# Weight clipping moved from the pool engine to the vector engine, with the weight load, the selector build and the weight transposes rescheduled around it

A Trainium2 kernel in raw Bass, reviewed for correctness before it was run.

## The reference

~~~python
import numpy as np
import jax
import jax.numpy as jnp
def _softmax(x, axis=-1):
    return jax.nn.softmax(x, axis=axis)
def _gelu(x):
    return jax.nn.gelu(x, approximate=True)
def _silu(x):
    return jax.nn.silu(x)
def _sigmoid(x):
    return jax.nn.sigmoid(x)
def _layernorm(x, axis=-1, eps=1e-05):
    m = jnp.mean(x, axis=axis, keepdims=True)
    v = jnp.var(x, axis=axis, keepdims=True)
    return (x - m) / jnp.sqrt(v + eps)
def _scatter_add(tgt, idx, src, axis=0):
    return tgt.at[idx].add(src)
def _segment_sum(src, seg, n):
    return jax.ops.segment_sum(src, seg, n)
kernel_name = 'mk_xattn_ffn_d1_seqx_r8_34cb50'
def setup_inputs(seed: int=0):
    np.random.seed(seed)
    _w = jnp.asarray
    def _rec_inputs():
        import jax
        import jax.numpy as jnp
        _rk = jax.random.key(seed)
        x = 4.136e-05 + 0.9999 * jax.random.normal(jax.random.fold_in(_rk, 1), (4, 256, 256), jnp.float32)
        _lenS = 256 - jax.random.randint(jax.random.fold_in(_rk, 7), (4,), 0, max(1, 256 // 4) + 1, jnp.int32)
        _lenS2 = 256 - jax.random.randint(jax.random.fold_in(_rk, 8), (4,), 0, max(1, 256 // 4) + 1, jnp.int32)
        _ctx_1024P = jax.random.normal(jax.random.fold_in(_rk, 11), (4, 16, 128), jnp.float32)
        _ctx_1024c = jax.random.dirichlet(jax.random.fold_in(_rk, 511), 0.3 * jnp.ones((16,), jnp.float32), (4, 256))
        _ctx_1024t = jnp.einsum('bsk,bkd->bsd', _ctx_1024c, _ctx_1024P)
        _ctx_1024t = _ctx_1024t * jax.lax.rsqrt(jnp.mean(jnp.square(_ctx_1024t)) + 1e-12) * 0.953939
        ctx_1024 = -0.000292821 + 1.00034 * (_ctx_1024t + 0.3 * jax.random.normal(jax.random.fold_in(_rk, 611), (4, 256, 128), jnp.float32))
        return (x, ctx_1024)
    x, ctx_1024 = _rec_inputs()
    def _L0_xattn_setup():
        import jax, jax.numpy as jnp
        import numpy as np
        import math
        B, L, DM = (2, 256, 128)
        DS, DC, EXP = (16, 4, 2)
        DI = EXP * DM
        DR = math.ceil(DM / 16)
        DT_MIN, DT_MAX, DT_FLOOR = (0.001, 0.1, 0.0001)
        def _ssm_forward(hidden_states, z, in_proj_w, conv_w, conv_b, x_proj_w, dt_proj_w, dt_proj_b, A_log, D):
            b = hidden_states.shape[0]
            x = jnp.einsum('ed,bld->bel', in_proj_w, hidden_states)
            xp = jnp.pad(x, ((0, 0), (0, 0), (DC - 1, 0)))
            xc = jax.lax.conv_general_dilated(xp, conv_w[:, None, :], window_strides=(1,), padding='VALID', dimension_numbers=('NCH', 'OIH', 'NCH'), feature_group_count=DI)
            u = jax.nn.silu(xc + conv_b[None, :, None])
            x_dbl = jnp.einsum('ke,bel->bkl', x_proj_w, u)
            dt_lo = x_dbl[:, :DR]
            Bm = x_dbl[:, DR:DR + DS]
            Cm = x_dbl[:, DR + DS:]
            delta = jax.nn.softplus(jnp.einsum('er,brl->bel', dt_proj_w, dt_lo) + dt_proj_b[None, :, None])
            A = -jnp.exp(A_log)
            def step(state, xs):
                d_t, B_t, C_t, u_t = xs
                dA = jnp.exp(d_t[..., None] * A)
                state = state * dA + (d_t * u_t)[..., None] * B_t[:, None, :]
                y_t = jnp.einsum('ben,bn->be', state, C_t)
                return (state, y_t)
            xs = (jnp.moveaxis(delta, -1, 0), jnp.moveaxis(Bm, -1, 0), jnp.moveaxis(Cm, -1, 0), jnp.moveaxis(u, -1, 0))
            state0 = jnp.zeros((b, DI, DS), delta.dtype)
            _, ys = jax.lax.scan(step, state0, xs)
            y = jnp.moveaxis(ys, 0, -1)
            y = y + D[None, :, None] * u
            y = y * jax.nn.silu(z)
            return jnp.swapaxes(y, 1, 2)
        key = jax.random.key(seed)
        ks = jax.random.split(key, 8)
        hidden_states = jax.random.normal(ks[0], (B, L, DM), jnp.float32)
        z = jax.random.normal(ks[1], (B, DI, L), jnp.float32)
        in_proj_w = jax.random.normal(ks[2], (DI, DM), jnp.float32) * DM ** (-0.5)
        conv_w = jax.random.normal(ks[3], (DI, DC), jnp.float32) * DC ** (-0.5)
        conv_b = jnp.zeros((DI,), jnp.float32)
        x_proj_w = jax.random.normal(ks[4], (DR + 2 * DS, DI), jnp.float32) * DI ** (-0.5)
        dt_std = DR ** (-0.5)
        dt_proj_w = jax.random.uniform(ks[5], (DI, DR), jnp.float32, -dt_std, dt_std)
        dt = jnp.exp(jax.random.uniform(ks[6], (DI,), jnp.float32) * (math.log(DT_MAX) - math.log(DT_MIN)) + math.log(DT_MIN))
        dt = jnp.clip(dt, DT_FLOOR)
        dt_proj_b = dt + jnp.log(-jnp.expm1(-dt))
        A_log = jnp.log(jnp.broadcast_to(jnp.arange(1, DS + 1, dtype=jnp.float32), (DI, DS)))
        D = jnp.ones((DI,), jnp.float32)
        return dict(hidden_states=hidden_states, z=z, in_proj_w=in_proj_w, conv_w=conv_w, conv_b=conv_b, x_proj_w=x_proj_w, dt_proj_w=dt_proj_w, dt_proj_b=dt_proj_b, A_log=A_log, D=D)
    _L0_xattn_all = _L0_xattn_setup()
    _L0_xattn_in = {k: v for k, v in _L0_xattn_all.items() if k in ('in_proj_w', 'conv_w', 'conv_b', 'x_proj_w', 'dt_proj_w', 'dt_proj_b', 'A_log', 'D')}
    del _L0_xattn_all
    def _L0_ffn_setup():
        import jax, jax.numpy as jnp
        import numpy as np
        D_MODEL = 256
        HIDDEN = 4 * D_MODEL
        B, S = (2, 512)
        def bit_linear(x, w, b):
            gamma_x = jnp.clip(jnp.max(jnp.abs(x), axis=-1, keepdims=True), 1e-05, None)
            scale_x = 127.0 / gamma_x
            x_dq = jnp.clip(jnp.round(x * scale_x), -128.0, 127.0) / scale_x
            x_ste = x + jax.lax.stop_gradient(x_dq - x)
            gamma_w = jnp.clip(jnp.mean(jnp.abs(w)), 1e-05, None)
            w_dq = jnp.clip(jnp.round(w / gamma_w), -1.0, 1.0) * gamma_w
            w_ste = w + jax.lax.stop_gradient(w_dq - w)
            return jnp.einsum('bsd,hd->bsh', x_ste, w_ste) + b
        key = jax.random.key(seed)
        ks = jax.random.split(key, 7)
        std = 0.02
        return {'x': jax.random.normal(ks[0], (B, S, D_MODEL), dtype=jnp.float32), 'gate_w': jax.random.normal(ks[1], (HIDDEN, D_MODEL), dtype=jnp.float32) * std, 'gate_b': jnp.zeros((HIDDEN,), dtype=jnp.float32), 'val_w': jax.random.normal(ks[2], (HIDDEN, D_MODEL), dtype=jnp.float32) * std, 'val_b': jnp.zeros((HIDDEN,), dtype=jnp.float32), 'out_w': jax.random.normal(ks[3], (D_MODEL, HIDDEN), dtype=jnp.float32) * std, 'out_b': jnp.zeros((D_MODEL,), dtype=jnp.float32)}
    _L0_ffn_all = _L0_ffn_setup()
    _L0_ffn_in = {k: v for k, v in _L0_ffn_all.items() if k in ('gate_w', 'gate_b', 'val_w', 'val_b', 'out_w', 'out_b')}
    del _L0_ffn_all
    return {'x': x, 'ctx_1024': ctx_1024, 'L0_xattn_in_proj_w': _L0_xattn_in['in_proj_w'], 'L0_xattn_conv_w': _L0_xattn_in['conv_w'], 'L0_xattn_conv_b': _L0_xattn_in['conv_b'], 'L0_xattn_x_proj_w': _L0_xattn_in['x_proj_w'], 'L0_xattn_dt_proj_w': _L0_xattn_in['dt_proj_w'], 'L0_xattn_dt_proj_b': _L0_xattn_in['dt_proj_b'], 'L0_xattn_A_log': _L0_xattn_in['A_log'], 'L0_xattn_D': _L0_xattn_in['D'], 'L0_ffn_gate_w': _L0_ffn_in['gate_w'], 'L0_ffn_gate_b': _L0_ffn_in['gate_b'], 'L0_ffn_val_w': _L0_ffn_in['val_w'], 'L0_ffn_val_b': _L0_ffn_in['val_b'], 'L0_ffn_out_w': _L0_ffn_in['out_w'], 'L0_ffn_out_b': _L0_ffn_in['out_b']}
def reference(x, ctx_1024, L0_xattn_in_proj_w, L0_xattn_conv_w, L0_xattn_conv_b, L0_xattn_x_proj_w, L0_xattn_dt_proj_w, L0_xattn_dt_proj_b, L0_xattn_A_log, L0_xattn_D, L0_ffn_gate_w, L0_ffn_gate_b, L0_ffn_val_w, L0_ffn_val_b, L0_ffn_out_w, L0_ffn_out_b):
    import jax
    import jax.numpy as jnp
    def _L0_xattn_ref(hidden_states, z, in_proj_w, conv_w, conv_b, x_proj_w, dt_proj_w, dt_proj_b, A_log, D):
        import jax, jax.numpy as jnp
        import numpy as np
        import math
        B, L, DM = (2, 256, 128)
        DS, DC, EXP = (16, 4, 2)
        DI = EXP * DM
        DR = math.ceil(DM / 16)
        DT_MIN, DT_MAX, DT_FLOOR = (0.001, 0.1, 0.0001)
        def _ssm_forward(hidden_states, z, in_proj_w, conv_w, conv_b, x_proj_w, dt_proj_w, dt_proj_b, A_log, D):
            b = hidden_states.shape[0]
            x = jnp.einsum('ed,bld->bel', in_proj_w, hidden_states)
            xp = jnp.pad(x, ((0, 0), (0, 0), (DC - 1, 0)))
            xc = jax.lax.conv_general_dilated(xp, conv_w[:, None, :], window_strides=(1,), padding='VALID', dimension_numbers=('NCH', 'OIH', 'NCH'), feature_group_count=DI)
            u = jax.nn.silu(xc + conv_b[None, :, None])
            x_dbl = jnp.einsum('ke,bel->bkl', x_proj_w, u)
            dt_lo = x_dbl[:, :DR]
            Bm = x_dbl[:, DR:DR + DS]
            Cm = x_dbl[:, DR + DS:]
            delta = jax.nn.softplus(jnp.einsum('er,brl->bel', dt_proj_w, dt_lo) + dt_proj_b[None, :, None])
            A = -jnp.exp(A_log)
            def step(state, xs):
                d_t, B_t, C_t, u_t = xs
                dA = jnp.exp(d_t[..., None] * A)
                state = state * dA + (d_t * u_t)[..., None] * B_t[:, None, :]
                y_t = jnp.einsum('ben,bn->be', state, C_t)
                return (state, y_t)
            xs = (jnp.moveaxis(delta, -1, 0), jnp.moveaxis(Bm, -1, 0), jnp.moveaxis(Cm, -1, 0), jnp.moveaxis(u, -1, 0))
            state0 = jnp.zeros((b, DI, DS), delta.dtype)
            _, ys = jax.lax.scan(step, state0, xs)
            y = jnp.moveaxis(ys, 0, -1)
            y = y + D[None, :, None] * u
            y = y * jax.nn.silu(z)
            return jnp.swapaxes(y, 1, 2)
        return _ssm_forward(hidden_states, z, in_proj_w, conv_w, conv_b, x_proj_w, dt_proj_w, dt_proj_b, A_log, D)
    def _L0_ffn_ref(x, gate_w, gate_b, val_w, val_b, out_w, out_b):
        import jax, jax.numpy as jnp
        import numpy as np
        D_MODEL = 256
        HIDDEN = 4 * D_MODEL
        B, S = (2, 512)
        def bit_linear(x, w, b):
            gamma_x = jnp.clip(jnp.max(jnp.abs(x), axis=-1, keepdims=True), 1e-05, None)
            scale_x = 127.0 / gamma_x
            x_dq = jnp.clip(jnp.round(x * scale_x), -128.0, 127.0) / scale_x
            x_ste = x + jax.lax.stop_gradient(x_dq - x)
            gamma_w = jnp.clip(jnp.mean(jnp.abs(w)), 1e-05, None)
            w_dq = jnp.clip(jnp.round(w / gamma_w), -1.0, 1.0) * gamma_w
            w_ste = w + jax.lax.stop_gradient(w_dq - w)
            return jnp.einsum('bsd,hd->bsh', x_ste, w_ste) + b
        gate = jax.nn.silu(bit_linear(x, gate_w, gate_b))
        val = bit_linear(x, val_w, val_b)
        return bit_linear(gate * val, out_w, out_b)
    x = x + _L0_xattn_ref(ctx_1024, _layernorm(x, axis=-1), L0_xattn_in_proj_w, L0_xattn_conv_w, L0_xattn_conv_b, L0_xattn_x_proj_w, L0_xattn_dt_proj_w, L0_xattn_dt_proj_b, L0_xattn_A_log, L0_xattn_D)
    x = x + _L0_ffn_ref(_layernorm(x, axis=-1), L0_ffn_gate_w, L0_ffn_gate_b, L0_ffn_val_w, L0_ffn_val_b, L0_ffn_out_w, L0_ffn_out_b)
    return x
_drawn_inputs = setup_inputs
def setup_inputs(seed=0):
    import zlib
    import numpy as np
    out = dict(_drawn_inputs(seed))
    spreads = {'L0_xattn_conv_b': (0.0, 0.1),
     'L0_xattn_D': (1.0, 0.2),
     'L0_ffn_gate_b': (0.0, 0.8),
     'L0_ffn_val_b': (0.0, 0.8),
     'L0_ffn_out_b': (0.0, 0.1)}
    factors = {'L0_xattn_dt_proj_w': 6.254,
     'L0_ffn_gate_w': 4.974,
     'L0_ffn_val_w': 4.63,
     'L0_ffn_out_w': 4.227}
    for name, (base, spread) in spreads.items():
        noise = np.random.default_rng([zlib.crc32(name.encode()), seed]).standard_normal(out[name].shape)
        drawn = base * np.exp(spread * noise) if base else spread * noise
        out[name] = jnp.asarray(drawn.astype(out[name].dtype))
    for name, factor in factors.items():
        out[name] = (out[name] * factor).astype(out[name].dtype)
    return out
~~~

## The kernel before

This version passed the check below.

Parts that the change does not touch are left out, as marked.

~~~python
from contextlib import ExitStack
import concourse.bass as bass
from concourse import mybir
F32 = mybir.dt.float32
BF16 = mybir.dt.bfloat16
I32 = mybir.dt.int32
ALU = mybir.AluOpType
ACT = mybir.ActivationFunctionType
AX = mybir.AxisListType
P = 128
B, L, DM, DI = 4, 256, 128, 256
G, BG = 2, 2
EH, LB = DI // P, L // P
NS, DR, TAPS = 16, 8, 4
GT = BG * LB
W = BG * L
HID = 4 * DI
HT = HID // P
BANK = 512
CH = HID // BANK
MAGIC = 12582912.0
RSQRT_SEED = float(0x5F3759DF)
EPS = 1e-5
FLOOR = 1e-5
QMAX = 127.0
NDR = 3
NST = 3
NWS = 4
UNITS = NS * EH
CROW = P
BIAS_AT = (20, 21, 25, 26, 30, 31)
SPLIT = 96
# ... lines 33 to 43 left out
def block_program(nc, x, ctx, in_proj_w, conv_w, conv_b, x_proj_w, dt_proj_w, dt_proj_b, A_log, D,
                  gate_w, gate_b, val_w, val_b, out_w, out_b, out):
    TILE = work_tiles()
    stack = ExitStack()
    with stack:
        def sb(name, shape, dt=F32):
            return stack.enter_context(nc.sbuf_tensor(name, shape, dt))
        def pb(name, shape, dt=F32):
            return stack.enter_context(nc.psum_tensor(name, shape, dt))
        def sem(name):
            return stack.enter_context(nc.semaphore(name))
# ... lines 55 to 62 left out
        convb = sb("convb", [P, EH])
        xproj = sb("xproj", [DR + 2 * NS, DI])
        dtw = sb("dtw", [P, EH, DR])
        dtb = sb("dtb", [P, EH])
        alog = sb("alog", [P, EH, NS])
        dskip = sb("dskip", [P, EH])
        wstage = sb("wstage", [P, 3, HT * DI])
        gw = wstage[:, 0].rearrange("p (t d) -> p t d", t=HT)
        vw = wstage[:, 1].rearrange("p (t d) -> p t d", t=HT)
        ow = wstage[:, 2].rearrange("p (t h) -> p t h", t=EH)
        gbias = sb("gbias", [SPLIT, HID])
        vbias = sb("vbias", [SPLIT, HID])
# ... lines 75 to 77 left out
        ctxT = sb("ctxT", [P, G, BG, L + TAPS - 1])
        xpM = sb("xpM", [P, EH, CROW])
        dtwT = sb("dtwT", [DR, EH, P])
        u = sb("u", [P, G, EH, W])
        proj = sb("proj", [CROW, W])
        split_hi = sb("split_hi", [CROW, W], BF16)
        split_mid = sb("split_mid", [CROW, W], BF16)
        cparts = sb("cparts", [CROW, G, W], BF16)
        bsb = sb("bsb", [P, 2, W])
        pre = sb("pre", [P, 2, W])
# ... lines 88 to 90 left out
        du = sb("du", [P, G, EH, W])
        aneg = sb("aneg", [P, EH, NS])
        skip = sb("skip", [P, G, EH, W])
        drive = sb("drive", [P, NDR, EH, W])
# ... lines 95 to 118 left out
        qT = sb("qT", [P, 2, W], BF16)
        gv = wstage[:, 0:2].rearrange("p a b -> p (a b)").rearrange("p (t h) -> p t h", t=GT)
        gT = sb("gT", [P, 2, HT, P], BF16)
        fin = wtap[:].rearrange("p k h e -> p (k h e)").rearrange("p (t d) -> p t d", t=GT)
# ... lines 123 to 126 left out
        ysum = pb("ysum", [P, GT, DI])
        s_first, s_small = sem("in_proj_and_taps_loaded"), sem("small_inputs_loaded")
        s_ctx = [sem(f"ctx_loaded{g}") for g in range(G)]
        s_x = [sem(f"x_loaded{g}") for g in range(G)]
        s_w, s_bias = sem("weights_loaded"), sem("biases_loaded")
        s_out = sem("out_stored")
        s_pool, s_dve, s_act = sem("pool_chain"), sem("dve_chain"), sem("act_chain")
        s_ident, s_const = sem("ident_ready"), sem("constants_ready")
        full = [sem(f"work_full{i}") for i in range(2)]
        read = [sem(f"work_read{i}") for i in range(2)]
# ... lines 137 to 143 left out
        s_forget = sem("first_decays_zero")
        s_sel = sem("selector_ready")
        s_bwide, s_bsb = sem("bwide_ready"), sem("bsb_ready")
        s_drive = sem("drive_ready")
# ... lines 148 to 151 left out
        s_gated = sem("ysum_read")
        s_wabs, s_wrec, s_wmag, s_wclip = (sem(n) for n in ("wabs_ready", "wrec_ready", "wmag_ready", "wclip_ready"))
        s_bpool, s_bact = sem("bias_pool_steps"), sem("bias_act_steps")
        s_x1, s_x1b = sem("x1_ready"), sem("x1b_ready")
        s_apart, s_q, s_deq = sem("apart_ready"), sem("q_ready"), sem("dequant_ready")
        s_gq = sem("gq_ready")
        s_fin = sem("fin_ready")
        block = stack.enter_context(nc.Block())
        def wait_full(eng, name):
            bank, k = TILE[name]
            eng.wait_ge(full[bank], k + 1)
            return work[bank]
        def release(ins, name):
            ins.then_inc(read[TILE[name][0]], 1)
        def wait_read(eng, name):
            bank, k = TILE[name]
            eng.wait_ge(read[bank], k + 1)
        @block.sync
        def _(sp):
            ctx_v = ctx.rearrange("b (c p) d -> p (b c) d", p=P)
            x_v = x.rearrange("b (c p) d -> p (b c) d", p=P)
            for g in range(G):
                sp.dma_start(ctx_in[:, g * GT:(g + 1) * GT], ctx_v[:, g * GT:(g + 1) * GT]).then_inc(s_ctx[g], 16)
            for g in range(G):
                sp.dma_start(x_in[:, g * GT:(g + 1) * GT], x_v[:, g * GT:(g + 1) * GT]).then_inc(s_x[g], 16)
            sp.dma_start(gw, gate_w.rearrange("(t p) d -> p t d", p=P)).then_inc(s_w, 16)
            sp.dma_start(vw, val_w.rearrange("(t p) d -> p t d", p=P)).then_inc(s_w, 16)
            sp.dma_start(ow, out_w.rearrange("(t p) d -> p t d", p=P)).then_inc(s_w, 16)
            row = lambda v, n: v.rearrange("(a n) -> a n", a=1).to_broadcast([n, v.shape[0]])
            sp.dma_start(gbias[:], row(gate_b, SPLIT)).then_inc(s_bias, 16)
            sp.dma_start(vbias[:], row(val_b, SPLIT)).then_inc(s_bias, 16)
            sp.dma_start(obias[:], row(out_b, P)).then_inc(s_bias, 16)
            out_v = out.rearrange("b (c p) d -> p (b c) d", p=P)
            for k in range(G * GT):
                sp.wait_ge(s_fin, k + 1)
                sp.dma_start(out_v[:, k], fin[:, k % GT]).then_inc(s_out, 16)
            sp.wait_ge(s_out, 16 * G * GT)
        @block.gpsimd
        def _(pool):
            done = [0]
            def link(ins):
                done[0] += 1
                ins.then_inc(s_pool, 1)
                pool.wait_ge(s_pool, done[0])
            link(nc.gpsimd.memset(ident[:], 0.0))
            nc.gpsimd.affine_select(out=ident[:], in_=ident[:], compare_op=ALU.not_equal, fill=1.0, base=0,
                                    pattern=[[-1, P]], channel_multiplier=1).then_inc(s_ident, 1)
            nc.gpsimd.memset(xpM[:], 0.0)
            nc.gpsimd.memset(ctxT[:, :, :, 0:TAPS - 1], 0.0)
            link(nc.gpsimd.memset(pick[:], 0.0))
            for j in range(1, 4):
                link(nc.gpsimd.affine_select(out=pick[:], in_=pick[:], compare_op=ALU.not_equal, fill=1.0,
                                             base=-32 * j, pattern=[[-1, 2 * NS]], channel_multiplier=1))
            nc.gpsimd.memset(ones[:], 1.0)
            nc.gpsimd.memset(apart[:], 0.0)
            nc.gpsimd.memset(cparts[:], 0.0).then_inc(s_const, 1)
            def skip_terms(g):
                for eh in range(EH):
                    wait_read(pool, f"xc{g}{eh}")
                    nc.gpsimd.tensor_scalar(skip[:, g, eh], u[:, g, eh], dskip[:, eh:eh + 1], 1.0,
                                            ALU.mult, ALU.mult).then_inc(s_skip, 1)
            pool.wait_ge(s_small, 16 * 6)
            skip_terms(0)
            def scan_drive(m):
                if m % NS == 0:
                    pool.wait_ge(s_du, EH * (m // NS + 1))
                pool.wait_ge(s_bsb, m + 1)
                if m >= NDR:
                    pool.wait_ge(s_scan, EH * (m - NDR + 1))
                nc.gpsimd.tensor_tensor(drive[:, m % NDR], du[:, m // NS],
                                        bsb[:, m % 2].unsqueeze(1).to_broadcast([P, EH, W]),
                                        ALU.mult).then_inc(s_drive, 1)
            def clip_weights():
                for m, w in enumerate((gw, vw, ow)):
                    pool.wait_ge(s_wmag, m + 1)
                    v = w.rearrange("p a b -> p (a b)")
                    nc.gpsimd.tensor_scalar(v, v, MAGIC + 1.0, MAGIC - 1.0, ALU.min, ALU.max).then_inc(s_wclip, 1)
            def scale_biases():
                pool.wait_ge(s_bias, 48)
                pool.wait_ge(s_wrec, 1)
                for m, v in enumerate((gbias, vbias)):
                    nc.gpsimd.tensor_scalar(v[:], v[:], wrec[0:SPLIT, m:m + 1], 1.0,
                                            ALU.mult, ALU.mult).then_inc(s_bpool, 1)
            def bias_rest(k):
                for m, v in enumerate((gbias, vbias)):
                    pool.wait_ge(s_bact, 2 * k + m + 1)
                    nc.gpsimd.tensor_tensor(v[:], v[:], bpart[:, m], ALU.subtract).then_inc(s_bpool, 1)
            def residual(g):
                pool.wait_ge(s_x1, g + 1)
                if g:
                    pool.wait_ge(s_fin, GT * g)
                for t in range(GT):
                    last = nc.gpsimd.tensor_tensor(x1b[:, t], x1[:, t], obias[:], ALU.add)
                last.then_inc(s_x1b, 1)
            for g in range(G):
                for n in range(NS):
                    scan_drive(g * NS + n)
                    if g == 0 and n == 4:
                        skip_terms(1)
                    if g == 0 and n == 8:
                        scale_biases()
                    if g == 0 and n == 9:
                        clip_weights()
                    if g == 0 and n == 12:
                        bias_rest(0)
                    if g == 0 and n == 14:
                        bias_rest(1)
                    if g == 1 and n == 2:
                        residual(0)
            residual(1)
        @block.scalar
        def _(act):
            done = [0]
            def link(ins):
                done[0] += 1
                ins.then_inc(s_act, 1)
                act.wait_ge(s_act, done[0])
            act.dma_start(inproj[:], in_proj_w.rearrange("(h p) d -> p h d", p=P)).then_inc(s_first, 16)
            act.dma_start(convw[:], conv_w.rearrange("(h p) k -> p h k", p=P)).then_inc(s_first, 16)
            for dst, src in ((xproj, x_proj_w),
                             (dtw, dt_proj_w.rearrange("(h p) k -> p h k", p=P)),
                             (convb, conv_b.rearrange("(h p) -> p h", p=P)),
                             (dtb, dt_proj_b.rearrange("(h p) -> p h", p=P)),
                             (alog, A_log.rearrange("(h p) k -> p h k", p=P)),
                             (dskip, D.rearrange("(h p) -> p h", p=P))):
                with nc.allow_non_contiguous_dma(reason="a few hundred numbers"):
                    act.dma_start(dst[:], src).then_inc(s_small, 16)
            act.wait_ge(s_const, 1)
            nc.scalar.activation(sel[:], pick[:].unsqueeze(2).to_broadcast([CROW, 2 * NS, P]),
                                 ACT.Copy).then_inc(s_sel, 1)
            for k in range(2):
                t = wait_full(act, f"conv{k}")
                release(nc.scalar.activation(wtapT[:, 2 * k:2 * k + 2].rearrange("p k h e -> p (k h e)"), t[:],
                                             ACT.Copy), f"conv{k}")
            t = wait_full(act, "xproj")
            v = t[:, 0:EH * 64].rearrange("p (h k) -> p h k", h=EH)
            for j in range(1, 4):
                nc.scalar.activation(xpM[:, :, 32 * j:32 * j + 2 * NS], v[:, :, DR:DR + 2 * NS], ACT.Copy)
            release(nc.scalar.activation(xpM[:, :, 0:DR], v[:, :, 0:DR], ACT.Copy), "xproj")
            t = wait_full(act, "dtw")
            release(nc.scalar.activation(dtwT[:], t[0:DR, 0:EH * P].rearrange("p (h e) -> p h e", h=EH), ACT.Copy), "dtw")
            def channels(g):
                for eh in range(EH):
                    t = wait_full(act, f"xc{g}{eh}")
                    release(nc.scalar.activation(u[:, g, eh], t[:], ACT.Silu, bias=convb[:, eh:eh + 1]), f"xc{g}{eh}")
            def projections(g):
                t = wait_full(act, f"proj{g}")
                if g:
                    act.wait_ge(s_cparts, g)
                release(nc.scalar.activation(proj[:], t[0:CROW, :], ACT.Copy), f"proj{g}")
            def pre_delta(g, eh):
                t = wait_full(act, f"pre{g}{eh}")
                if g:
                    act.wait_ge(s_du, EH * (g - 1) + eh + 1)
                nc.scalar.activation(mag[:, eh], t[:], ACT.Abs, bias=dtb[:, eh:eh + 1])
                release(nc.scalar.activation(pre[:, eh], t[:], ACT.Identity, bias=dtb[:, eh:eh + 1]), f"pre{g}{eh}")
# ... lines 308 to 311 left out
            def spread_b(m):
                act.wait_ge(s_bwide, m + 1)
                if m >= 2:
                    act.wait_ge(s_drive, m - 1)
                nc.scalar.activation(bsb[:, m % 2], bwide[:], ACT.Copy).then_inc(s_bsb, 1)
            def gates(k):
                t = wait_full(act, f"z{k}")
# ... lines 319 to 334 left out
            def weight_sum(m):
                if m == 0:
                    act.wait_ge(s_w, 48)
                else:
                    act.wait_ge(s_wabs, m)
                nc.scalar.activation(junk, (gw, vw, ow)[m].rearrange("p a b -> p (a b)"), ACT.Abs,
                                     accum_out=wabs[:, m:m + 1]).then_inc(s_wabs, 1)
            def weight_round(m):
                act.wait_ge(s_wrec, 1)
                v = (gw, vw, ow)[m].rearrange("p a b -> p (a b)")
                nc.scalar.activation(v, v, ACT.Copy, bias=MAGIC, scale=wrec[:, m:m + 1]).then_inc(s_wmag, 1)
            def weight_rows(m, k):
                name = f"w{'gvo'[m]}{k}"
                t = wait_full(act, name)
                if m < 2:
                    dst = (gwT, vwT)[m][:, k // 2, (k % 2) * BANK:(k % 2 + 1) * BANK]
                else:
                    dst = owT[:, 2 * k:2 * k + 2].rearrange("p h d -> p (h d)")
                release(nc.scalar.activation(dst, t[:], ACT.Copy, bias=-MAGIC), name)
            def bias_part(k, m):
                v, rows = ((gbias, grow), (vbias, vrow))[m]
                act.wait_ge(s_bpool, 2 * k + m + 1)
                r = slice(32 * k, 32 * k + 32)
                last = nc.scalar.activation(rows[r], v[r], ACT.Copy)
                if k < 2:
                    last = nc.scalar.activation(bpart[:, m], v[:], ACT.Copy)
                last.then_inc(s_bact, 1)
            def ffn_columns(g):
                name = f"acol{g}"
                t = wait_full(act, name)
                release(nc.scalar.activation(acol[:], t[0:SPLIT, :], ACT.Copy), name)
                for k in range(2):
                    t = wait_full(act, f"q{g}{k}")
                    release(nc.scalar.activation(qT[:, :, k * 2 * P:(k + 1) * 2 * P],
                                                 t[:].rearrange("p (d t) -> p d t", d=2), ACT.Copy, bias=-MAGIC),
                            f"q{g}{k}")
            def ffn_silu(g, t, c):
                name = f"gate{g}{t}{c}"
                bank = wait_full(act, name)
                if t == 0 and c == 0:
                    act.wait_ge(s_deq, g + 1)
                release(nc.scalar.activation(gv[:, t, c * BANK:(c + 1) * BANK], bank[:], ACT.Silu,
                                             scale=gam[:, 2, t:t + 1]), name)
            def ffn_hidden(g, step):
# ... lines 379 to 383 left out
                release(nc.scalar.activation(gT[:, t % 2, 4 * k:4 * k + 4].rearrange("p h t -> p (h t)"), bank[:],
                                             ACT.Copy, bias=-MAGIC), name)
            act.wait_ge(s_small, 16 * 6)
            channels(0)
            projections(0)
# ... lines 389 to 391 left out
            link(nc.scalar.activation(aneg[:], alog[:], ACT.Exp))
            link(nc.scalar.activation(aneg[:], aneg[:], ACT.Copy, scale=-1.0))
            exp_ln(0, 0)
            exp_ln(0, 1)
            spread_b(0)
            spread_b(1)
            for j in range(UNITS):
                decays(j)
                if j == 1:
                    channels(1)
                    for k in range(B):
                        gates(k)
                    spread_b(2)
                if j % EH == 0 and j:
                    spread_b(j // EH + 2)
                if j == 6:
                    projections(1)
                if j == 8:
                    pre_delta(1, 0)
                if j == 9:
                    exp_ln(1, 0)
                if j == 10:
                    pre_delta(1, 1)
                if j == 11:
                    exp_ln(1, 1)
                if j in (4, 5, 7):
                    weight_sum(min(j - 4, 2))
                if j in (15, 16, 17):
                    weight_round(j - 15)
                if 19 <= j < 31:
                    weight_rows((j - 19) // 4, (j - 19) % 4)
                if j in BIAS_AT:
                    bias_part(*divmod(BIAS_AT.index(j), 2))
            for j in range(UNITS):
                decays(UNITS + j)
                if j % EH == 0 and UNITS + j < 2 * UNITS - 2 * EH:
                    spread_b((UNITS + j) // EH + 2)
                if j == 2:
                    ffn_columns(0)
                if j == 6:
                    for k in range(GT * CH):
                        ffn_silu(0, k // CH, k % CH)
                if 17 <= j < 29:
                    ffn_hidden(0, j - 17)
            ffn_columns(1)
            for k in range(GT * CH):
                ffn_silu(1, k // CH, k % CH)
            for k in range(12):
                ffn_hidden(1, k)
        @block.vector
        def _(dve):
            done = [0]
            def link(ins):
                done[0] += 1
                ins.then_inc(s_dve, 1)
                dve.wait_ge(s_dve, done[0])
            def rsqrt(out_, var, k):
                ve, y, a = nv[:, 0, 0:k], out_, nv[:, 2, 0:k]
# ... lines 450 to 473 left out
            last.then_inc(s_forget, 1)
            dve.wait_ge(s_first, 32)
            for k in range(TAPS):
                for eh in range(EH):
                    nc.vector.tensor_scalar(wtap[:, k, eh], inproj[:, eh], convw[:, eh, k:k + 1], None,
                                            ALU.mult).then_inc(s_wtap, 1)
            def context(g):
                t = wait_full(dve, f"ctx{g}")
                release(nc.vector.tensor_copy(ctxT[:, g, :, TAPS - 1:],
                                              t[:].rearrange("p (b l) -> p b l", b=BG)), f"ctx{g}")
            context(0)
            for g in range(G):
                dve.wait_ge(s_x[g], 16)
            normalise(xhat, x_in, B * LB).then_inc(s_xhat, 1)
            def split_c(g):
                wait_read(dve, f"proj{g}")
                dve.wait_ge(s_const, 1)
                link(nc.vector.tensor_copy(split_hi[:], proj[:]))
                nc.vector.tensor_copy(cparts[32:64, g], split_hi[32:64])
                link(nc.vector.tensor_tensor(proj[64:CROW], proj[64:CROW], split_hi[64:CROW], ALU.subtract))
                link(nc.vector.tensor_copy(split_mid[64:CROW], proj[64:CROW]))
                nc.vector.tensor_copy(cparts[64:96, g], split_mid[64:96])
                link(nc.vector.tensor_tensor(proj[96:CROW], proj[96:CROW], split_mid[96:CROW], ALU.subtract))
                nc.vector.tensor_copy(cparts[96:CROW, g], proj[96:CROW]).then_inc(s_cparts, 1)
            def deltas(g, eh):
                dve.wait_ge(s_expln, EH * g + eh + 1)
                t = du[:, g, eh]
                link(nc.vector.tensor_scalar(t, mag[:, eh], 1.0, -1.0, ALU.add, ALU.add))
                link(nc.vector.tensor_tensor(t, t, mag[:, eh], ALU.subtract))
                link(nc.vector.scalar_tensor_tensor(t, pre[:, eh], 0.0, t, ALU.max, ALU.subtract))
                link(nc.vector.tensor_tensor(delta[:, g, eh], t, lnw[:, eh], ALU.add))
                nc.vector.tensor_tensor(t, delta[:, g, eh], u[:, g, eh], ALU.mult).then_inc(s_du, 1)
            def scan(i):
                dve.wait_ge(s_decay, i + 1)
                dve.wait_ge(s_drive, i // EH + 1)
                if i >= NST:
                    dve.wait_ge(s_wst, i - NST + 1)
                nc.vector.tensor_tensor_scan(state[:, i % NST], decay[i % 2][:], drive[:, i // EH % NDR, i % EH], 0.0,
                                             ALU.mult, ALU.add).then_inc(s_scan, 1)
            def weigh(i):
                dve.wait_ge(s_scan, i + 1)
                dve.wait_ge(s_cwide, i // EH + 1)
                if i >= NWS:
                    dve.wait_ge(s_ysum, i - NWS + 1)
                nc.vector.tensor_tensor(wstate[:, i % NWS], state[:, i % NST], cwide[:],
                                        ALU.mult).then_inc(s_wst, 1)
            def gate_and_add(g):
                dve.wait_ge(s_ysum, UNITS * (g + 1))
                if g:
                    dve.wait_ge(s_x1b, g)
                for b in range(BG):
                    wait_read(dve, f"z{BG * g + b}")
                v = x1.rearrange("p t e -> p (t e)")
                ins = nc.vector.tensor_tensor(v, ysum[:].rearrange("p t e -> p (t e)"),
                                              szT[:, g].rearrange("p t e -> p (t e)"), ALU.mult)
                ins.then_inc(s_gated, 1)
                dve.wait_ge(s_gated, g + 1)
                nc.vector.tensor_tensor(v, v, x_in[:, g * GT:(g + 1) * GT].rearrange("p t e -> p (t e)"),
                                        ALU.add).then_inc(s_x1, 1)
                dve.wait_ge(s_x1, g + 1)
            def weight_scales():
                t = wait_full(dve, "wsum")
                release(nc.vector.tensor_scalar(wgam[:, 0:3], t[:, 0:3], 1.0 / (DI * HID), FLOOR, ALU.mult, ALU.max),
                        "wsum")
                wait_read(dve, "wsum")
                nc.vector.reciprocal(wrec[:, 0:3], wgam[:, 0:3]).then_inc(s_wrec, 1)
            def scales(row, src, t0, t1):
                link(nc.vector.tensor_scalar(gam[:, src, t0:t1], gam[:, src, t0:t1], FLOOR, None, ALU.max))
                link(nc.vector.reciprocal(gam[:, row, t0:t1], gam[:, src, t0:t1]))
                link(nc.vector.tensor_scalar(gam[:, row, t0:t1], gam[:, row, t0:t1], QMAX, None, ALU.mult))
            def ffn_input(g):
                if g:
                    wait_read(dve, f"q{g - 1}1")
                link(normalise(hn, x1, GT))
                link(nc.vector.tensor_reduce(gam[:, 0], hn, axis=AX.X, op=ALU.max, apply_absolute_value=True))
                scales(1, 0, 0, GT)
                for m in range(2):
                    last = nc.vector.tensor_scalar(gam[:, 2 + m], gam[:, 0], wgam[:, m:m + 1], 1.0 / QMAX,
                                                   ALU.mult, ALU.mult)
                last.then_inc(s_deq, 1)
                for t in range(GT):
                    nc.vector.tensor_scalar(hn[:, t], hn[:, t], gam[:, 1, t:t + 1], MAGIC,
                                            ALU.mult, ALU.add).then_inc(s_q, 1)
                s, col = gam[:, 1], apart[:].rearrange("p t (j i) -> p t j i", j=3)
                wide = lambda v: v.unsqueeze(2).to_broadcast([P, GT, 3])
                link(nc.vector.tensor_copy(ahi[:, 0], s))
                nc.vector.tensor_copy(col[:, :, :, 0], wide(ahi[:, 0]))
                link(nc.vector.tensor_tensor(gam[:, 4], s, ahi[:, 0], ALU.subtract))
# ... lines 562 to 565 left out
            def ffn_value(g, t, c):
                name = f"val{g}{t}{c}"
                bank = wait_full(dve, name)
                wait_read(dve, f"gate{g}{t}{c}")
                v = gv[:, t, c * BANK:(c + 1) * BANK]
                release(nc.vector.scalar_tensor_tensor(v, bank[:], gam[:, 3, t:t + 1], v, ALU.mult, ALU.mult), name)
            def ffn_quantise(g, t):
                wait_read(dve, f"val{g}{t}{CH - 1}")
                link(nc.vector.tensor_reduce(gam[:, 5, t:t + 1], gv[:, t], axis=AX.X, op=ALU.max,
                                             apply_absolute_value=True))
                scales(6, 5, t, t + 1)
                nc.vector.tensor_scalar(gam[:, 7, t:t + 1], gam[:, 5, t:t + 1], wgam[:, 2:3], 1.0 / QMAX,
                                        ALU.mult, ALU.mult)
                nc.vector.tensor_scalar(gv[:, t], gv[:, t], gam[:, 6, t:t + 1], MAGIC,
                                        ALU.mult, ALU.add).then_inc(s_gq, 1)
            def ffn_output(g, t):
                name = f"out{g}{t}"
                bank = wait_full(dve, name)
                dve.wait_ge(s_x1b, g + 1)
                if g:
                    dve.wait_ge(s_out, 16 * (GT * (g - 1) + GT))
                ins = nc.vector.scalar_tensor_tensor(fin[:, t], bank[:, 0:DI], gam[:, 7, t:t + 1], x1b[:, t],
                                                     ALU.mult, ALU.add)
                ins.then_inc(s_fin, 1)
                dve.wait_ge(s_fin, g * GT + t + 1)
                release(nc.vector.tensor_copy(nv[:, 0, 0:1], nv[:, 0, 0:1]), name)
            split_c(0)
            deltas(0, 0)
            deltas(0, 1)
            context(1)
            for j in range(UNITS):
                scan(j)
                if j:
                    weigh(j - 1)
                if j == 8:
                    split_c(1)
                if j in (11, 13):
                    deltas(1, (j - 11) // 2)
                if j == 12:
                    weight_scales()
            weigh(UNITS - 1)
            for j in range(UNITS):
                scan(UNITS + j)
                if j:
                    weigh(UNITS + j - 1)
                if j == 0:
                    gate_and_add(0)
                    ffn_input(0)
                if 9 <= j < 17:
                    t, c = divmod(j - 9, CH)
                    ffn_value(0, t, c)
                    if c == CH - 1:
                        ffn_quantise(0, t)
                if j >= 20 and j % 3 == 2:
                    ffn_output(0, (j - 20) // 3)
            weigh(2 * UNITS - 1)
            gate_and_add(1)
            ffn_input(1)
            for t in range(GT):
                for c in range(CH):
                    ffn_value(1, t, c)
                ffn_quantise(1, t)
# ... lines 628 to 630 left out
        def _(pe):
# ... lines 632 to 650 left out
            for k in range(TAPS):
# ... lines 652 to 658 left out
                if k % 2:
                    fill(last, name)
            pe.wait_ge(s_small, 16 * 6)
            t = work_tile("xproj")
            for eh in range(EH):
                last = turn(t[:, eh * 64:eh * 64 + DR + 2 * NS], xproj[:, eh * P:(eh + 1) * P])
            fill(last, "xproj")
            t = work_tile("dtw")
# ... lines 667 to 669 left out
            def convolve(g):
                if g == 0:
                    pe.wait_ge(s_const, 1)
                    wait_read(pe, "conv1")
                wait_read(pe, f"ctx{g}")
# ... lines 675 to 681 left out
            def project(g):
# ... lines 683 to 686 left out
                for eh in range(EH):
                    wait_read(pe, f"xc{g}{eh}")
                    last = nc.tensor.matmul(t[0:CROW, :], lhsT=xpM[:, eh], rhs=u[:, g, eh], start=eh == 0,
                                            stop=eh == EH - 1)
                fill(last, name)
# ... lines 692 to 707 left out
            def add_to_y(src, g, eh, start):
                for k in range(GT):
                    last = nc.tensor.matmul(ysum[:, k, eh * P:(eh + 1) * P], lhsT=src[:, k * P:(k + 1) * P],
                                            rhs=ident[:], start=start and k % LB == 0, stop=True,
                                            is_transpose=True, skip_group_check=True)
                return last
# ... lines 714 to 719 left out
            def spread_b(m):
                if m % NS == 0:
                    pe.wait_ge(s_cparts, m // NS + 1)
                if m == 0:
                    pe.wait_ge(s_sel, 1)
                if m:
                    pe.wait_ge(s_bsb, m)
                nc.tensor.matmul(bwide[:], lhsT=sel[:, m % NS], rhs=cparts[:, m // NS], start=True,
                                 stop=True).then_inc(s_bwide, 1)
            def spread_c(m):
                if m:
                    pe.wait_ge(s_wst, EH * m)
                nc.tensor.matmul(cwide[:], lhsT=sel[:, NS + m % NS], rhs=cparts[:, m // NS], start=True,
                                 stop=True).then_inc(s_cwide, 1)
            def sum_step(i):
# ... lines 735 to 737 left out
            def scan_step(i):
                m = i // EH
                if i % EH == 0 and m + 2 < G * NS:
                    spread_b(m + 2)
                if i % EH == 0 and m:
                    spread_c(m)
                if i == UNITS + 1:
# ... lines 745 to 747 left out
            def weight_sum():
                t = work_tile("wsum")
                pe.wait_ge(s_wabs, 3)
                fill(nc.tensor.matmul(t[:, 0:3], lhsT=ones[:], rhs=wabs[:, 0:3], start=True, stop=True), "wsum")
            def weight_rows(m, k):
                name = f"w{'gvo'[m]}{k}"
                t = work_tile(name)
                pe.wait_ge(s_wclip, m + 1)
                for b in range(4):
                    if m < 2:
                        src = (gw, vw)[m][:, (k % 2) * 4 + b, (k // 2) * P:(k // 2 + 1) * P]
                    else:
                        src = ow[:, b % 2, (2 * k + b // 2) * P:(2 * k + b // 2 + 1) * P]
                    last = turn(t[:, b * P:(b + 1) * P], src)
                fill(last, name)
# ... lines 763 to 778 left out
            def ffn_product(g, t, c, kind):
                name = f"{kind}{g}{t}{c}"
                bank = work_tile(name)
                if t == 0 and c == 0 and kind == "gate":
                    wait_read(pe, f"q{g}1")
                    wait_read(pe, "wv3")
# ... lines 785 to 823 left out
                        ffn_output(g, t)
            convolve(0)
            project(0)
            pre_delta(0, 0)
            pre_delta(0, 1)
            context(1)
            spread_b(0)
            spread_c(0)
            spread_b(1)
            convolve(1)
            for k in range(B):
                gates(k)
            skips(0)
            for j in range(UNITS):
                scan_step(j)
                if j == 4:
                    project(1)
                if j in (6, 7):
                    pre_delta(1, j - 6)
                if j == 9:
                    weight_sum()
                if 17 <= j < 29:
                    weight_rows((j - 17) // 4, (j - 17) % 4)
            for j in range(UNITS):
                scan_step(UNITS + j)
                ffn_step(0, j)
            sum_step(2 * UNITS - 1)
            for j in range(2, UNITS):
                ffn_step(1, j)
_INS = ["x", "ctx_1024", "L0_xattn_in_proj_w", "L0_xattn_conv_w", "L0_xattn_conv_b", "L0_xattn_x_proj_w",
        "L0_xattn_dt_proj_w", "L0_xattn_dt_proj_b", "L0_xattn_A_log", "L0_xattn_D", "L0_ffn_gate_w",
        "L0_ffn_gate_b", "L0_ffn_val_w", "L0_ffn_val_b", "L0_ffn_out_w", "L0_ffn_out_b"]
def kernel(**inputs):
    import numpy as np
    import concourse.bacc as bacc
    from concourse.bass_utils import run_bass_kernel_spmd
    nc = bacc.Bacc("TRN2", target_bir_lowering=False, num_devices=1)
    arrays, args = {}, []
    for name in _INS:
        a = np.ascontiguousarray(inputs[name])
        arrays[f"in_{name}"] = a
        args.append(nc.dram_tensor(f"in_{name}", a.shape, mybir.dt.from_np(a.dtype), kind="ExternalInput").ap())
    args.append(nc.dram_tensor("out_0", (B, L, DI), F32, kind="ExternalOutput").ap())
    block_program(nc, *args)
# ... lines 868 to 870 left out
~~~

## The change

The gpsimd engine already builds the scan's drive products and the bias splits, so the ternary clip of the three feed-forward weight matrices moves to the vector engine, one matrix at a time at scan steps 17, 19 and 21. The transposes on the tensor engine and their evacuation on the scalar engine shift to later steps to match. At the start, the large weight loads wait until the small parameters have arrived. The scalar engine also evacuates the transposed convolution taps before it builds the selector, so the first convolution can start sooner.

~~~diff
--- before.py
+++ after.py
@@ -173,8 +173,9 @@
             for g in range(G):
                 sp.dma_start(ctx_in[:, g * GT:(g + 1) * GT], ctx_v[:, g * GT:(g + 1) * GT]).then_inc(s_ctx[g], 16)
             for g in range(G):
                 sp.dma_start(x_in[:, g * GT:(g + 1) * GT], x_v[:, g * GT:(g + 1) * GT]).then_inc(s_x[g], 16)
+            sp.wait_ge(s_small, 16 * 6)
             sp.dma_start(gw, gate_w.rearrange("(t p) d -> p t d", p=P)).then_inc(s_w, 16)
             sp.dma_start(vw, val_w.rearrange("(t p) d -> p t d", p=P)).then_inc(s_w, 16)
             sp.dma_start(ow, out_w.rearrange("(t p) d -> p t d", p=P)).then_inc(s_w, 16)
             row = lambda v, n: v.rearrange("(a n) -> a n", a=1).to_broadcast([n, v.shape[0]])
@@ -220,13 +221,8 @@
                     pool.wait_ge(s_scan, EH * (m - NDR + 1))
                 nc.gpsimd.tensor_tensor(drive[:, m % NDR], du[:, m // NS],
                                         bsb[:, m % 2].unsqueeze(1).to_broadcast([P, EH, W]),
                                         ALU.mult).then_inc(s_drive, 1)
-            def clip_weights():
-                for m, w in enumerate((gw, vw, ow)):
-                    pool.wait_ge(s_wmag, m + 1)
-                    v = w.rearrange("p a b -> p (a b)")
-                    nc.gpsimd.tensor_scalar(v, v, MAGIC + 1.0, MAGIC - 1.0, ALU.min, ALU.max).then_inc(s_wclip, 1)
             def scale_biases():
                 pool.wait_ge(s_bias, 48)
                 pool.wait_ge(s_wrec, 1)
                 for m, v in enumerate((gbias, vbias)):
@@ -249,10 +245,8 @@
                     if g == 0 and n == 4:
                         skip_terms(1)
                     if g == 0 and n == 8:
                         scale_biases()
-                    if g == 0 and n == 9:
-                        clip_weights()
                     if g == 0 and n == 12:
                         bias_rest(0)
                     if g == 0 and n == 14:
                         bias_rest(1)
@@ -275,15 +269,15 @@
                              (alog, A_log.rearrange("(h p) k -> p h k", p=P)),
                              (dskip, D.rearrange("(h p) -> p h", p=P))):
                 with nc.allow_non_contiguous_dma(reason="a few hundred numbers"):
                     act.dma_start(dst[:], src).then_inc(s_small, 16)
-            act.wait_ge(s_const, 1)
-            nc.scalar.activation(sel[:], pick[:].unsqueeze(2).to_broadcast([CROW, 2 * NS, P]),
-                                 ACT.Copy).then_inc(s_sel, 1)
             for k in range(2):
                 t = wait_full(act, f"conv{k}")
                 release(nc.scalar.activation(wtapT[:, 2 * k:2 * k + 2].rearrange("p k h e -> p (k h e)"), t[:],
                                              ACT.Copy), f"conv{k}")
+            act.wait_ge(s_const, 1)
+            nc.scalar.activation(sel[:], pick[:].unsqueeze(2).to_broadcast([CROW, 2 * NS, P]),
+                                 ACT.Copy).then_inc(s_sel, 1)
             t = wait_full(act, "xproj")
             v = t[:, 0:EH * 64].rearrange("p (h k) -> p h k", h=EH)
             for j in range(1, 4):
                 nc.scalar.activation(xpM[:, :, 32 * j:32 * j + 2 * NS], v[:, :, DR:DR + 2 * NS], ACT.Copy)
@@ -417,10 +411,10 @@
                 if j in (4, 5, 7):
                     weight_sum(min(j - 4, 2))
                 if j in (15, 16, 17):
                     weight_round(j - 15)
-                if 19 <= j < 31:
-                    weight_rows((j - 19) // 4, (j - 19) % 4)
+                if 20 <= j < 32:
+                    weight_rows((j - 20) // 4, (j - 20) % 4)
                 if j in BIAS_AT:
                     bias_part(*divmod(BIAS_AT.index(j), 2))
             for j in range(UNITS):
                 decays(UNITS + j)
@@ -536,8 +530,12 @@
                 release(nc.vector.tensor_scalar(wgam[:, 0:3], t[:, 0:3], 1.0 / (DI * HID), FLOOR, ALU.mult, ALU.max),
                         "wsum")
                 wait_read(dve, "wsum")
                 nc.vector.reciprocal(wrec[:, 0:3], wgam[:, 0:3]).then_inc(s_wrec, 1)
+            def clip_weights(m):
+                dve.wait_ge(s_wmag, m + 1)
+                v = wstage[:, m]
+                nc.vector.tensor_scalar(v, v, MAGIC + 1.0, MAGIC - 1.0, ALU.min, ALU.max).then_inc(s_wclip, 1)
             def scales(row, src, t0, t1):
                 link(nc.vector.tensor_scalar(gam[:, src, t0:t1], gam[:, src, t0:t1], FLOOR, None, ALU.max))
                 link(nc.vector.reciprocal(gam[:, row, t0:t1], gam[:, src, t0:t1]))
                 link(nc.vector.tensor_scalar(gam[:, row, t0:t1], gam[:, row, t0:t1], QMAX, None, ALU.mult))
@@ -602,8 +600,10 @@
                 if j in (11, 13):
                     deltas(1, (j - 11) // 2)
                 if j == 12:
                     weight_scales()
+                if j in (17, 19, 21):
+                    clip_weights((j - 17) // 2)
             weigh(UNITS - 1)
             for j in range(UNITS):
                 scan(UNITS + j)
                 if j:
@@ -841,10 +841,10 @@
                 if j in (6, 7):
                     pre_delta(1, j - 6)
                 if j == 9:
                     weight_sum()
-                if 17 <= j < 29:
-                    weight_rows((j - 17) // 4, (j - 17) % 4)
+                if 19 <= j < 31:
+                    weight_rows((j - 19) // 4, (j - 19) % 4)
             for j in range(UNITS):
                 scan_step(UNITS + j)
                 ffn_step(0, j)
             sum_step(2 * UNITS - 1)
~~~

## The check

The check is the build for the chip, then a run in the instruction-level simulator with its race detector on. The run must end, and the outputs must be finite and agree with the reference within bounds. The ways it can end:

A. it passes
B. a data race: two accesses to the same memory (SBUF, PSUM or DRAM) that nothing orders, a PSUM bank conflict among them
C. a semaphore race: a wait that different increments can meet, or an increment or clear that is not ordered with a wait and can change what the wait sees
D. deadlock or hang: instructions wait on each other for ever, whether the build finds the cycle, the simulator stops, or the run times out
E. NaN or inf turns up in an output or on the way
F. wrong values: finite, but they differ from the reference by more than the check allows
G. a read of memory that was never written or still holds another tile's data, or an access out of bounds
H. the build refuses the kernel: no space, an operand or instruction that the hardware rules do not allow, or a check of the builder such as low-precision accumulation
I. the chip stops the program with an error

## The review, before the run

**Clip on the vector engine, `wstage[:, m]`.** This is the old `gw`, `vw` or `ow` as a flat [128, 2048] view. The scalar engine rounds it in place in `weight_round(m)` and increments `s_wmag`. The vector engine waits on `dve.wait_ge(s_wmag, m + 1)`, clips in place and increments `s_wclip`. The tensor engine reads after `pe.wait_ge(s_wclip, m + 1)`. There are three increments per semaphore, each from one in-order engine, and no producer is left on gpsimd. The later overwrite through `gv` is ordered after the transposes: `ffn_product` waits for `wv3` to be read, and the scalar engine itself waits for those tiles.

**Can the clip block the scan?** `clip_weights(0)` follows `scan(17)`, which waits for `s_decay` 18. The scalar engine issues `decays(17)` after `weight_round(0)` and `weight_round(1)`, so `s_wmag` is already on its way. At step 19, `scan(19)` needs `decays(19)`, which comes after all three rounds. Rounding needs `s_wrec` from vector step 12. There is no cycle.

**Transposes at tensor steps 19..30.** The two ranges give 12 tiles each, `19 <= j < 31` and `20 <= j < 32`, and UNITS is 32, so none is cut off. First use of each matrix is at steps 19, 23 and 27; the clips are at vector steps 17, 19 and 21. Work tiles are taken in the same order as before (after `wsum`, before `acol0`), so the bank and trip numbers from `work_tiles()` still match.

**Least trusted place: the tensor-to-scalar gap shrinks from two steps to one.**
- Scalar step j waits for a tile filled at tensor step j-1.
- Tensor step j-1 should need `weigh(j-2)`, which the vector engine issues at step j-1 after `scan(j-1)`. Of the decays, that needs none after `decays(j-1)`, already issued.
- Even if tensor step j-1 summed unit j-1, it would need no decay after `decays(j)`, and that precedes the wait in scalar step j.
- For a free bank, tensor step 21 (`wg2`) needs `wg0` read at scalar step 20. Tensor step 30 (`wo3`) needs `wo1` read at scalar step 29. Both come earlier.
- Scalar `spread_b(17)` at step 30 waits for the tensor engine to enter step 30. That follows `wo2` at tensor step 29, whose bank needs `wo0` read at scalar step 28.

**gpsimd without the clip.** `bias_rest(0)` after drive 12 waits for `s_bact` 1 and 2, from scalar steps 20 and 21. Those steps now first wait for `wg0` and `wg1` from tensor steps 19 and 20. These need scans through 20 and drive 10, which is done. `bias_rest(1)` after drive 14 waits for scalar steps 25 and 26; the tiles come from tensor steps 24 and 25 and need drive 12. `spread_b(15)` at scalar step 26 needs `s_drive` 14, which is drive 13, issued after `bias_rest(0)`. No cycle appears. The remaining gpsimd accesses keep their own waits (`s_bias`, `s_wrec`, `s_bact`, `s_x1`), so none relied on the removed `s_wmag` wait.

**Selector moved.** `act.wait_ge(s_const, 1)` still precedes the read of `pick` and every scalar write to `xpM`, which gpsimd zeroes. The two copies now ahead of it touch only `wtapT` and work banks, ordered by `wait_full`. The tensor engine waits on `s_sel` before its first use of `sel`. `s_const` depends only on gpsimd setup.

**Delayed weight loads.** Six loads of 16 give exactly 96 on `s_small`. They go out first on the scalar queue with no wait on SP. `weight_sum(0)` still waits for `s_w` 48, the full count.

**Build rules and numerics.** The positional `tensor_scalar` form with two immediates is already used on this engine. The operand is fp32 in SBUF starting at partition 0. `MAGIC + 1.0` and `MAGIC - 1.0` are exact in fp32, and min then max gives the same values as before. An exact in-place view has no partial overlap, which is the case the Trainium skill's "VectorE: DVE Perf Modes" page warns about. Port sharing with gpsimd can only delay work.

**Not visible.** `work_tiles()`, `sum_step` and some aliases (`x1`, `hn`, `junk`) are omitted, but the change does not reorder their users.

Chances: A 93%, B 2%, C 1%, D 2%, E 0.3%, F 0.7%, G 0.4%, H 0.4%, I 0.2%.

Forecast: A

## The result

The version passed the check.

## Which parts matter

Each of these was run through the same check:

- the change without its part at lines 224 to 254 (from `def clip_weights():`) of the kernel before: failed with a data race ("RaceCondition: Single-core race (core 0) / READ(wstage) without proper synchronization with prior op WRITE(wstage) which is Pool instruction #33, but this READ is only synchronized with Pool instructions through #29. / Prior Instruction I-148 :  PL TensorScalarPtr wait:S[wmag_ready]>=1 out=[dt.float32@wstage_set:[[6144, 128], [1, 2048]]] in=[dt.float32@wstage_set:[[6144, 128], [1, 2048]], 12582913, 12582911] op0=AluOpType.min reverse0=False op1=AluOpType.max reverse1=False apply_transpose=False is_tensor_scalar_addr=False is_scalar_tensor_tensor=False is")
- the change without its part at lines 279 to 281 (from `act.wait_ge(s_const, 1)`) of the kernel before: failed with a data race ("RaceCondition: Single-core race (core 0) / WRITE(sel) without proper synchronization with prior op WRITE(sel) which is Activation instruction #9, but this WRITE is only synchronized with Activation instructions through #0. / Prior Instruction I-244 : ACT Activation wait:S[constants_ready]>=1 out=[dt.bfloat16@sel_set:[[4096, 128], [1, 4096]]] in=[dt.bfloat16@pick_set:[[32, 128], [1, 32], [0, 128]], 0, 1, 0] func=ActivationFunctionType.Copy  update:S[selector_ready]++1")
- the change without its part at lines 286 to 422 (from `t = wait_full(act, "xproj")`) of the kernel before: failed with a data race ("RaceCondition: Single-core race (core 0) / WRITE(xpM) without proper synchronization with prior op WRITE(xpM) which is Pool instruction #8, but this WRITE is only synchronized with Pool instructions through #7. / Prior Instruction I-87 :  PL Memset out=[dt.float32@xpM_set:[[256, 128], [1, 256]]] mode=Const constant=0 ")

## Why

The change relocates work between engines and moves waits. It holds because each relocated piece exists once, and because each wait still stands ahead of everything that leaned on it.

**Weight clip.** In the new code `weight_round` on the scalar engine raises `s_wmag`, and `dve.wait_ge(s_wmag, m + 1)` guards the in-place clip. The clip raises `s_wclip`, and `pe.wait_ge(s_wclip, m + 1)` guards the transposes. `s_wclip` gets three increments from one engine.

With the gpsimd definition and call left in, two engines clip the same bytes and raise the same semaphore. That run failed with a race on `wstage`: a read not ordered after a Pool write. For the first matrix, the one in the message, neither the vector clip nor the first transposes would then be tied to the Pool clip. The vector clip's own wait is on `s_wmag` and the scan ahead of it waits for drive 8, while the Pool clips follow drive 9; the wait of the transposes can be satisfied by vector increments. The message does not say which of the two was the reader. Clipping twice would give the same numbers, so a comparison of values alone could have missed this.

**Selector build.** `sel` is now written once, after the `conv` copies. With the old block also kept, the run failed on two writes of `sel`, both on the scalar engine. The detector does not accept program order within that engine as ordering for these two writes.

**The wait on `s_const`.** `act.wait_ge(s_const, 1)` guards more than `pick`. It also orders the scalar copies into `xpM` after `nc.gpsimd.memset(xpM[:], 0.0)`. With the late block left out, the run failed on `xpM`: the scalar write was ordered through Pool instruction #7, and the memset is #8. In the gpsimd code that memset comes directly after the instruction that raises `s_ident`, so an order inherited through `ident` would stop one instruction short. The author's position, after the two `conv` copies and before the `xproj` copies, keeps both guards. One block later, after the `xproj` copies, would lose the `xpM` guard, judging by that run.

**Where the clips sit in the scan (not run).** Transposes of the three matrices start at tensor steps 19, 23 and 27. The vector engine clips at steps 17, 19 and 21. Vector step j runs `weigh(j - 1)` before the clip, and that needs `spread_c((j - 1) // 2)`, issued at tensor step 2·((j - 1) // 2).

For the first matrix, step 20 would still work, since `weigh(19)` needs tensor step 18. Step 21 would not. The tensor engine would stand at step 19 waiting for `s_wclip`, while `weigh(20)` waits for `spread_c(10)` at tensor step 20. By the same count the limits for the others are vector steps 24 and 28. The chosen steps leave slack of 3, 5 and 7.

**Biases.** `bias_rest(0)` waits for `s_bact` 1 and 2 from scalar steps 20 and 21, which now follow tiles `wg0` and `wg1`. Those come from tensor steps 19 and 20. The drives they need are issued before the wait, so the pool engine does not hold what it waits for.

**Not settled.** No run isolates the vector clip, the tensor-side shift or the new `sp.wait_ge(s_small, 16 * 6)`. The part with the late selector build spans lines 286 to 422 and so also takes in the scalar-side shift. That run stopped at `xpM`, so it says nothing about the shift. Whether the shifts are needed for correctness or only for timing is open.

## On a chip

The simulator pass leaves speed open: the clip is an fp32 SBUF-to-SBUF `tensor_scalar`, and the Trainium skill's "SBUF — State Buffer" page says a VectorE operation in a two-port mode and a GpSimd operation lock each other out of the shared port pair, so the clips may delay the drive products. By that page this is blocking, not corruption. No chip run is shown.

## The review in hindsight

The forecast was right. Two steps decided it, and the runs bear both out. One is that "no producer is left on gpsimd" for `s_wclip`: leaving that producer in gave a race. The other is that `act.wait_ge(s_const, 1)` "still precedes the read of `pick` and every scalar write to `xpM`": taking the late wait out raced on exactly `xpM`.

There are two small flaws. The review says the six small loads "go out first on the scalar queue", but the `inproj` and `convw` loads precede them; nothing depends on this. It also gave its least trust to the one-step gap between tensor and scalar engines, which no run isolates, and did not work out how late a clip could sit before `weigh` and `spread_c` closed a cycle.

## What to carry to other kernels

When work moves to another engine, check that the old copy and its semaphore increment are gone: two in-place writers sharing one completion semaphore raced here even though the operation gives the same values twice. When a wait moves, list every later access on that engine that leaned on it, not only the instruction beside it; here one wait guarded both `pick` and `xpM`. Off the tensor engine, do not count on program order within one engine to order two writes of the same buffer: the detector refused that on the scalar engine.
